# Rescheduling of the attention kernel's T splits, first score block and batch tail, with the key bias of the first block moved to the Vector engine

A Trainium2 kernel in raw Bass, reviewed for correctness before it was run.

## The reference

~~~python
import numpy as np
import jax
import jax.numpy as jnp
def _softmax(x, axis=-1):
    return jax.nn.softmax(x, axis=axis)
def _gelu(x):
    return jax.nn.gelu(x, approximate=True)
def _silu(x):
    return jax.nn.silu(x)
def _sigmoid(x):
    return jax.nn.sigmoid(x)
def _layernorm(x, axis=-1, eps=1e-5):
    m = jnp.mean(x, axis=axis, keepdims=True)
    v = jnp.var(x, axis=axis, keepdims=True)
    return (x - m) / jnp.sqrt(v + eps)
def _scatter_add(tgt, idx, src, axis=0):
    return tgt.at[idx].add(src)
def _segment_sum(src, seg, n):
    return jax.ops.segment_sum(src, seg, n)
kernel_name = 'mk_conv_seq_d1_conv_nchw512_abba49'
def setup_inputs(seed: int = 0):
    np.random.seed(seed)
    _w = jnp.asarray
    def _rec_inputs():
        import jax
        import jax.numpy as jnp
        _gk = jax.random.key(seed)
        x = 7.22e-05 + 1 * jax.random.normal(jax.random.fold_in(_gk, 1), (16, 512, 32, 32), jnp.float32)
        return x
    x = _rec_inputs()
    def _L0_conv_setup():
        import jax, jax.numpy as jnp
        import numpy as np
        import math
        B, C, H, W = (16, 512, 32, 32)
        GROUPS = 32
        EPS = 1e-05
        def group_norm(x, w, b):
            Bx, Cx, Hx, Wx = x.shape
            xg = x.reshape(Bx, GROUPS, Cx // GROUPS, Hx, Wx)
            mean = xg.mean(axis=(2, 3, 4), keepdims=True)
            var = xg.var(axis=(2, 3, 4), keepdims=True)
            xg = (xg - mean) * jax.lax.rsqrt(var + EPS)
            xn = xg.reshape(Bx, Cx, Hx, Wx)
            return xn * w[None, :, None, None] + b[None, :, None, None]
        key = jax.random.key(seed)
        ks = jax.random.split(key, 4)
        x = jax.random.normal(ks[0], (B, C, H, W), dtype=jnp.float32)
        gn_w = jnp.ones((C,), dtype=jnp.float32)
        gn_b = jnp.zeros((C,), dtype=jnp.float32)
        qkv_w = jax.random.normal(ks[1], (3 * C, C), dtype=jnp.float32) * (1.0 / math.sqrt(C))
        qkv_b = jnp.zeros((3 * C,), dtype=jnp.float32)
        out_w = jax.random.normal(ks[2], (C, C), dtype=jnp.float32) * (1.0 / math.sqrt(C))
        out_b = jnp.zeros((C,), dtype=jnp.float32)
        return {'x': x, 'gn_w': gn_w, 'gn_b': gn_b, 'qkv_w': qkv_w, 'qkv_b': qkv_b, 'out_w': out_w, 'out_b': out_b}
    _L0_conv_all = _L0_conv_setup()
    _L0_conv_in = {k: v for k, v in _L0_conv_all.items() if k in ('gn_w', 'gn_b', 'qkv_w', 'qkv_b', 'out_w', 'out_b', )}
    del _L0_conv_all
    return {
        "x": x,
        "L0_conv_gn_w": _L0_conv_in["gn_w"],
        "L0_conv_gn_b": _L0_conv_in["gn_b"],
        "L0_conv_qkv_w": _L0_conv_in["qkv_w"],
        "L0_conv_qkv_b": _L0_conv_in["qkv_b"],
        "L0_conv_out_w": _L0_conv_in["out_w"],
        "L0_conv_out_b": _L0_conv_in["out_b"],
    }
def reference(x, L0_conv_gn_w, L0_conv_gn_b, L0_conv_qkv_w, L0_conv_qkv_b, L0_conv_out_w, L0_conv_out_b):
    import jax
    import jax.numpy as jnp
    def _L0_conv_ref(x, gn_w, gn_b, qkv_w, qkv_b, out_w, out_b):
        import jax, jax.numpy as jnp
        import numpy as np
        import math
        B, C, H, W = (16, 512, 32, 32)
        GROUPS = 32
        EPS = 1e-05
        def group_norm(x, w, b):
            Bx, Cx, Hx, Wx = x.shape
            xg = x.reshape(Bx, GROUPS, Cx // GROUPS, Hx, Wx)
            mean = xg.mean(axis=(2, 3, 4), keepdims=True)
            var = xg.var(axis=(2, 3, 4), keepdims=True)
            xg = (xg - mean) * jax.lax.rsqrt(var + EPS)
            xn = xg.reshape(Bx, Cx, Hx, Wx)
            return xn * w[None, :, None, None] + b[None, :, None, None]
        Bx, Cx, Hx, Wx = x.shape
        N = Hx * Wx
        h = group_norm(x, gn_w, gn_b)
        hf = h.reshape(Bx, Cx, N)
        qkv = jnp.einsum('oc,bcn->bon', qkv_w, hf) + qkv_b[None, :, None]
        q, k, v = jnp.split(qkv, 3, axis=1)
        q = q.transpose(0, 2, 1)
        v = v.transpose(0, 2, 1)
        scale = 1.0 / math.sqrt(Cx)
        attn = jnp.einsum('bnc,bcm->bnm', q, k) * scale
        attn = jax.nn.softmax(attn, axis=-1)
        o = jnp.einsum('bnm,bmc->bnc', attn, v)
        o = o.transpose(0, 2, 1)
        o = jnp.einsum('oc,bcn->bon', out_w, o) + out_b[None, :, None]
        return x + o.reshape(Bx, Cx, Hx, Wx)
    def _gn(v, G=32, eps=1e-5):
        B_, C_, H_, W_ = v.shape
        g = v.reshape(B_, G, C_ // G, H_, W_)
        m = jnp.mean(g, axis=(2, 3, 4), keepdims=True)
        s = jnp.var(g, axis=(2, 3, 4), keepdims=True)
        return ((g - m) / jnp.sqrt(s + eps)).reshape(v.shape)
    def _ln_c(v, eps=1e-6):
        m = jnp.mean(v, axis=1, keepdims=True)
        s = jnp.var(v, axis=1, keepdims=True)
        return (v - m) / jnp.sqrt(s + eps)
    def _ln_t(v, eps=1e-5):
        m = jnp.mean(v, axis=-1, keepdims=True)
        s = jnp.var(v, axis=-1, keepdims=True)
        return (v - m) / jnp.sqrt(s + eps)
    def _to_tokens(v):
        B_, C_, H_, W_ = v.shape
        return v.reshape(B_, C_, H_ * W_).transpose(0, 2, 1)
    def _from_tokens(t, like):
        B_, C_, H_, W_ = like.shape
        return t.transpose(0, 2, 1).reshape(B_, C_, H_, W_)
    x = _L0_conv_ref(x, L0_conv_gn_w, L0_conv_gn_b, L0_conv_qkv_w, L0_conv_qkv_b, L0_conv_out_w, L0_conv_out_b)
    return x
_drawn_inputs = setup_inputs
def setup_inputs(seed=0):
    import zlib
    import numpy as np
    out = dict(_drawn_inputs(seed))
    spreads = {'L0_conv_gn_w': (1.0, 0.6),
     'L0_conv_gn_b': (0.0, 0.1),
     'L0_conv_qkv_b': (0.0, 0.1),
     'L0_conv_out_b': (0.0, 0.1)}
    factors = {}
    for name, (base, spread) in spreads.items():
        noise = np.random.default_rng([zlib.crc32(name.encode()), seed]).standard_normal(out[name].shape)
        drawn = base * np.exp(spread * noise) if base else spread * noise
        out[name] = jnp.asarray(drawn.astype(out[name].dtype))
    for name, factor in factors.items():
        out[name] = (out[name] * factor).astype(out[name].dtype)
    return out
~~~

## The kernel before

This version passed the check below.

Parts that the change does not touch are left out, as marked.

~~~python
from contextlib import ExitStack
import numpy as np
import concourse.bass as bass
from concourse import mybir
FP32 = mybir.dt.float32
FP32R = mybir.dt.float32r
ALU = mybir.AluOpType
ACT = mybir.ActivationFunctionType
AX = mybir.AxisListType
P = 128
B, C, H, W = 16, 512, 32, 32
N = H * W
GROUPS = 32
EPS = 1e-5
SCALE = 1.0 / float(C) ** 0.5
CT = C // P
MT = N // P
HALF = 512
NB = N // HALF
DMA = 16
T0, S0, V0, A0, UNITS = 0, 8, 36, 44, 52
T_ORDER = [(0, 1), (1, 1), (2, 1), (3, 1), (0, 0), (1, 0), (2, 0), (3, 0)]
A22, S1, A11, S2, S3, A12, S4 = range(7)
PRODUCTS = [(A11, "b11"), (A12, "b21"), (S1, "t1"), (S2, "t2"), (S3, "t3"), (A22, "t4"), (S4, "b22")]
P_A11, P_A12, P_S1, P_S2, P_S3, P_A22, P_S4 = range(7)
T_SUM = {S1: (1, 2), S2: (3, 5), S3: (4, 6), S4: (7, 8)}
BQ, BK, BV, GW, GB, BO = (CT * i for i in range(6))
def attention_kernel(nc, x, wq, wk, wv, wo_t, cols, block_avg, out):
    x_v = x.rearrange("b (k p) n -> b p k n", p=P)
    out_v = out.rearrange("b (k p) n -> b p k n", p=P)
    w_v = [[w.rearrange("(k p) n -> p k n", p=P) for w in pair] for pair in ((wk, wq), (wv, wo_t))]
    ctx = ExitStack()
    with ctx:
        def sb(name, shape, dt=FP32):
            return ctx.enter_context(nc.sbuf_tensor(name, shape, dt))
        def sem(name):
            return ctx.enter_context(nc.semaphore(name))
# ... lines 38 to 63 left out
        stats_d = nc.dram_tensor("stats_d", (C, NB * 6), FP32).ap()
        pair_d = nc.dram_tensor("pair_d", (C, 2), FP32).ap()
        sum_row, inv_row = (nc.dram_tensor(n, (NB, HALF), FP32).ap() for n in ("sum_row", "inv_row"))
        bias_row = nc.dram_tensor("bias_row", (1, N), FP32).ap()
        ring = ctx.enter_context(nc.psum_tensor("ring", [P, 8, HALF], FP32))
# ... lines 69 to 81 left out
        def moving(t_h, t_r, name, kk):
            if name[0] == "t":
                return t_r[:, 2 * (int(name[1]) - 1) + kk, :]
            kb, half = int(name[1]) - 1, int(name[2]) - 1
            return t_h[:, 2 * kb + kk, half * HALF:(half + 1) * HALF]
        def v_part(t, m):
            return t[:, 8 + m, :]
        def p_tiles(t, nb, m, count=1):
            at = 16 * nb + m
            return t[:, at:at + count, :]
        def t_bank(b, j):
            return (j + 1) % 8 if b == 0 else j
        u_bank = [4, 5, 6, 0]
        s_col = sem("cols_loaded")
        s_avg = sem("avg_loaded")
        s_w = [[sem(f"weights{w}_loaded{k}") for k in range(CT)] for w in range(2)]
        s_x = [sem(f"x_loaded{k}") for k in range(CT)]
        s_ones, s_half, s_warm = sem("ones_set"), sem("minus_half_set"), sem("elementwise_ready")
        s_whi = [sem(f"weights{w}_hi_done") for w in range(2)]
        s_wlo = [sem(f"weights{w}_lo_done") for w in range(2)]
        s_rows = [sem(f"rows_weighted{w}") for w in range(2)]
# ... lines 103 to 138 left out
        NORM, GSTEP = 8, 4
# ... lines 140 to 144 left out
        def _(sp):
# ... lines 146 to 156 left out
            def key_bias(b):
# ... lines 158 to 160 left out
                if b > 0:
                    sp.wait_ge(s_kb, b)
                with nc.allow_non_contiguous_dma(reason="1024 numbers"):
                    sp.dma_start(key_raw[:, :], bias_row[0, :].rearrange("(m p) -> p m", p=P)).then_inc(s_bias_in, DMA)
# ... lines 165 to 174 left out
            def own_sums(b, nb):
                sp.wait_ge(s_allsum, b * 2 + nb + 1)
                sp.dma_start(sum_row[nb:nb + 1, :], stage[0:1, 8 * nb + 1, :]).then_inc(s_sum_out, DMA)
                sp.wait_ge(s_sum_out, (b * 2 + nb + 1) * DMA)
                sp.dma_start(own_sum[:, :], sum_row[nb, :].rearrange("(p f) -> p f", p=P)).then_inc(s_sum_in, DMA)
# ... lines 180 to 207 left out
        def _(pe):
# ... lines 209 to 218 left out
            def product_step(w, k, banks, between=None):
                pe.wait_ge(s_wlo[w], k + 1)
                for i in range(CT):
                    cs = slice(i * P, (i + 1) * P)
                    if w == 1 and k == 0 and i == CT - 1:
                        pe.wait_ge(s_prod_lo[0], 1)
                    if i == 2 and between:
                        between()
# ... lines 227 to 239 left out
            for k in range(CT):
                product_step(0, k, range(CT), first_mean if k == CT - 1 else None)
            pe.wait_ge(s_norm, 4)
            nc.tensor.matmul(ps_var, avg[:, :], spread[:, :], start=True, stop=True).then_inc(s_var, 1)
            for k in range(CT):
                product_step(1, k, u_bank, first_vectors if k == CT - 1 else None)
            def t_bank_free(b, j):
                if b > 0:
                    pe.wait_ge(s_scaled, (b - 1) * 8 + j + 1)
                elif j < 3:
                    pe.wait_ge(s_prod_lo[0], CT)
                elif j < 6:
                    pe.wait_ge(s_prod_lo[1], j - 2)
                elif j == 6:
                    pe.wait_ge(s_vec_sb, 3)
                else:
                    pe.wait_ge(s_prod_lo[1], CT)
            def t_bank_read(b, bank):
                j = [t_bank(b, j) for j in range(8)].index(bank)
                if j < 2:
                    pe.wait_ge(s_a21, b * 2 + j + 1)
                else:
                    pe.wait_ge(s_tsum, b * 8 + (1, 2, 4, 6, 7, 8)[j - 2])
            def t_units(b):
                for j, (i, half) in enumerate(T_ORDER):
                    here, cs = slice(half * HALF, (half + 1) * HALF), slice(i * P, (i + 1) * P)
# ... lines 266 to 270 left out
                    for k in range(CT):
                        if j == 0:
                            pe.wait_ge(s_hlo, b * CT + k + 1)
                        a = three(at, g_hi[:, k, cs], g_lo[:, k, cs], h_hi[:, k, here], h_lo[:, k, here],
                                  k == 0, k == CT - 1)
                    a.then_inc(s_unit, 1)
            def score_products(b):
                for p, (a, name) in enumerate(PRODUCTS):
                    own_bank = p in (P_A12, P_S1, P_S4)
                    for i in range(CT):
                        cs = slice(i * P, (i + 1) * P)
                        if i == 0:
                            pe.wait_ge(s_tlo, b * 14 + 2 * a + 2)
                            if name[0] == "t":
                                pe.wait_ge(s_hplo, b * 4 + int(name[1]))
                        if p in (P_A11, P_A12):
                            t_bank_read(b, 4 * own_bank + i)
                        elif p == P_S1:
                            pe.wait_ge(s_c11, b * 4 + i + 1)
                        elif p == P_S2:
                            pe.wait_ge(s_p1, b * 4 + i + 1)
                        elif p == P_S3:
                            pe.wait_ge(s_p2, b * 4 + i + 1)
                        elif p == P_A22:
                            pe.wait_ge(s_p3, b * 4 + i + 1)
                        else:
# ... lines 297 to 299 left out
                        for kk in range(2):
                            m = three(at, t_part(r_hi, a, kk)[:, cs], t_part(r_lo, a, kk)[:, cs],
                                      moving(h_hi, r_hi, name, kk), moving(h_lo, r_lo, name, kk),
                                      opens and kk == 0, kk == 1, not opens)
                        m.then_inc(s_unit, 1)
            def v_units(b):
                for m in range(MT):
# ... lines 307 to 311 left out
                    if b == 0 and m == 0:
                        pe.wait_ge(s_prod_lo[1], CT)
                    for k in range(CT):
                        a = three(ring[:, m, :], h_hi[:, k, ms], h_lo[:, k, ms], u_hi[:, k, :], u_lo[:, k, :],
                                  k == 0, k == CT - 1)
                    a.then_inc(s_unit, 1)
            def output_units(b, nb):
                for c in range(CT):
                    cs = slice(c * P, (c + 1) * P)
                    pe.wait_ge(s_vlo, b * 8 + CT * nb + c + 1)
                    for m in range(MT):
# ... lines 323 to 326 left out
                        a = three(ring[:, CT * nb + c, :], v_part(v_hi_all, m)[:, cs], v_part(v_lo_all, m)[:, cs],
                                  p_tiles(r_hi, nb, m)[:, 0, :], p_tiles(r_lo, nb, m)[:, 0, :], m == 0, m == MT - 1)
                    a.then_inc(s_unit, 1)
            v_hi_all, v_lo_all = r_hi, r_lo
            for b in range(B):
# ... lines 332 to 337 left out
        def _(act):
            def weight_part(w, k):
                act.wait_ge(s_w[w][k], 2 * DMA)
                nc.scalar.activation(w_hi[w][:, 2 * k:2 * k + 2, :], raw[w][:, 2 * k:2 * k + 2, :],
                                     ACT.Copy).then_inc(s_whi[w], 1)
            def product_part(w, i, dst, src):
                act.wait_ge(s_prod[w], i + 1)
                nc.scalar.activation(dst[:, i, :], src, ACT.Identity).then_inc(s_prod_hi[w], 1)
            def h_hi_part(k):
                nc.scalar.activation(h_hi[:, k, :], xs[:, k, :], ACT.Identity, bias=h_bias[:, k:k + 1],
# ... lines 348 to 351 left out
            def h_combined_part(b, c):
                act.wait_ge(s_hsum, b * 4 + c + 1)
                nc.scalar.activation(r_hi[:, 2 * c:2 * c + 2, :], stage[:, 8 + 2 * c:10 + 2 * c, :],
                                     ACT.Copy).then_inc(s_hphi, 1)
            def wq_wk_rows(k):
                act.wait_ge(s_wlo[0], k + 1)
                for side, bias in ((0, BQ), (1, BK)):
                    rows = raw[0][:, 2 * k + side, :]
                    nc.scalar.activation(rows, rows, ACT.Identity,
                                         scale=col[:, bias + k:bias + k + 1]).then_inc(s_rows[0], 1)
            def first_full(k):
                act.wait_ge(s_rows_sum[0], DMA)
                if k == CT - 1:
                    act.wait_ge(s_vec, 2)
                h_full_part(k, s_first[k])
            for k in range(CT):
                weight_part(0, k)
            act.wait_ge(s_col, DMA)
            for k in (0, 2, 1, 3):
                wq_wk_rows(k)
# ... lines 372 to 375 left out
            weight_part(1, 2)
            act.wait_ge(s_norm, NORM)
            h_hi_part(0)
            h_hi_part(1)
# ... lines 380 to 389 left out
            for c in range(CT):
                h_combined_part(0, c)
            act.wait_ge(s_vec_sb, 2)
            def copy_a21(b, kk):
                act.wait_ge(s_unit, b * UNITS + T0 + kk + 1)
                if kk == 0:
                    act.wait_ge(s_dot, (b + 1) * CT)
                nc.scalar.activation(stage[:, t_full["a21"] + kk, :], ring[:, t_bank(b, kk), :], ACT.Identity,
                                     bias=t_bias[:, kk:kk + 1]).then_inc(s_a21, 1)
            def t_direct_part(b, a, kk):
                j = {A22: 2, A11: 4, A12: 6}[a] + kk
                i = T_ORDER[j][0]
                act.wait_ge(s_unit, b * UNITS + T0 + j + 1)
                nc.scalar.activation(t_part(r_hi, a, kk), ring[:, t_bank(b, j), :], ACT.Identity,
                                     bias=t_bias[:, i:i + 1]).then_inc(s_thi, 1)
            def t_sum_part(b, a, kk):
                act.wait_ge(s_tsum, b * 8 + T_SUM[a][kk])
                nc.scalar.activation(t_part(r_hi, a, kk), stage[:, t_full[a] + kk, :], ACT.Copy).then_inc(s_thi, 1)
            def copy_scores(b, p, i, m, to, done):
                act.wait_ge(s_unit, b * UNITS + S0 + 4 * p + i + 1)
                nc.scalar.activation(stage[:, to, :], ring[:, i, :], ACT.Identity,
                                     bias=keybias[:, m:m + 1]).then_inc(done, 1)
            def shift_input(b, k):
                if b == 0 and k == 0:
                    act.wait_ge(s_vec_sb, 3)
                nc.scalar.activation(xs[:, k, :], xs[:, k, :], ACT.Identity,
                                     bias=out_bias[:, k:k + 1]).then_inc(s_shifted, 1)
            def exponential(b, nb, q):
                act.wait_ge(s_sub, b * 8 + nb * CT + q + 1)
                here = stage[:, 8 * nb + 2 * q:8 * nb + 2 * q + 2, :]
                nc.scalar.activation(here, here, ACT.Exp, scale=SCALE).then_inc(s_exp, 1)
            def p_part(b, nb, q):
                act.wait_ge(s_exp, b * 8 + nb * CT + q + 1)
                if nb == 0 and q == 0:
                    act.wait_ge(s_unit, b * UNITS + V0)
                nc.scalar.activation(p_tiles(r_hi, nb, 2 * q, 2), stage[:, 8 * nb + 2 * q:8 * nb + 2 * q + 2, :],
                                     ACT.Copy).then_inc(s_phi, 1)
            def v_hi_part(b, m):
                act.wait_ge(s_unit, b * UNITS + V0 + m + 1)
                nc.scalar.activation(v_part(r_hi, m), ring[:, m, :], ACT.Identity).then_inc(s_vhi, 1)
            for b in range(B):
                copy_a21(b, 0)
                copy_a21(b, 1)
                for kk in range(2):
                    t_direct_part(b, A22, kk)
                for kk in range(2):
                    t_sum_part(b, S1, kk)
                for kk in range(2):
                    t_direct_part(b, A11, kk)
                for a in (S2, S3):
                    for kk in range(2):
                        t_sum_part(b, a, kk)
                for kk in range(2):
                    t_direct_part(b, A12, kk)
                for kk in range(2):
                    t_sum_part(b, S4, kk)
                act.wait_ge(s_kb, b + 1)
                for i in range(CT):
                    copy_scores(b, P_A11, i, i, i, s_p1)
                for k in range(CT):
                    shift_input(b, k)
                act.wait_ge(s_tlo, (b + 1) * 14)
                for i in range(CT):
                    copy_scores(b, P_S2, i, i, 8 + i, s_p2)
                for i in range(CT):
                    copy_scores(b, P_S3, i, CT + i, 12 + i, s_p3)
                for i in range(CT):
                    copy_scores(b, P_A22, i, CT + i, CT + i, s_c21)
                exponential(b, 0, 0)
                p_part(b, 0, 0)
                exponential(b, 0, 1)
                v_hi_part(b, 0)
                p_part(b, 0, 1)
                exponential(b, 0, 2)
                v_hi_part(b, 1)
                p_part(b, 0, 2)
                exponential(b, 0, 3)
                v_hi_part(b, 2)
                p_part(b, 0, 3)
                v_hi_part(b, 3)
                v_hi_part(b, 4)
                v_hi_part(b, 5)
                exponential(b, 1, 0)
                p_part(b, 1, 0)
                v_hi_part(b, 6)
                v_hi_part(b, 7)
                for q in range(1, CT):
                    exponential(b, 1, q)
                    p_part(b, 1, q)
                if b + 1 < B:
                    act.wait_ge(s_affine, (b + 1) * 3)
                    act.wait_ge(s_unit, b * UNITS + A0)
                    for k in range(CT):
                        if k == 0:
                            act.wait_ge(s_sum_out, (b * 2 + 1) * DMA)
                        h_full_part(k, s_hf)
                        h_hi_part(k)
                    for c in range(CT):
                        if c == 0:
                            act.wait_ge(s_unit, b * UNITS + A0 + CT)
                        h_combined_part(b + 1, c)
        @block.gpsimd
        def _(pool):
            nc.gpsimd.memset(minus_half[:, :], -0.5).then_inc(s_half, 1)
            pool.wait_ge(s_half, 1)
            nc.gpsimd.tensor_tensor(rstd[:, :], minus_half[:, :], minus_half[:, :], ALU.add).then_inc(s_warm, 1)
            def rows(w, k):
                return raw[0][:, 2 * k:2 * k + 2, :] if w == 0 else wo_rows[k][:, :]
            def add_rows(w):
                sides = 2 - w
                pool.wait_ge(s_rows[w], 2 * sides)
                nc.gpsimd.dma_start(rows(w, 2), rows(w, 0), accum_op=ALU.add).then_inc(s_even[w], DMA)
                pool.wait_ge(s_rows[w], 4 * sides)
                nc.gpsimd.dma_start(rows(w, 3), rows(w, 1), accum_op=ALU.add).then_inc(s_odd[w], DMA)
            def sum_rows(w):
                pool.wait_ge(s_even[w], DMA)
                pool.wait_ge(s_odd[w], DMA)
                nc.gpsimd.dma_start(rows(w, 3), rows(w, 2), accum_op=ALU.add).then_inc(s_rows_sum[w], DMA)
            add_rows(0)
            pool.wait_ge(s_warm, 1)
# ... lines 510 to 514 left out
            def key_dot_all(b):
                lone_wait(pool, s_dot, (b + 1) * CT)
                nc.gpsimd.partition_all_reduce(h_full[:, 1, :], h_full[:, 0, :], P,
                                               bass.bass_isa.ReduceOp.add).then_inc(s_dotall, 1)
            def max_all(b, nb):
                lone_wait(pool, s_rmax[nb], (b + 1) * 7)
# ... lines 521 to 524 left out
            def sum_all(b, nb):
                lone_wait(pool, s_tree, b * 6 + nb * 3 + 3)
                nc.gpsimd.partition_all_reduce(stage[:, 8 * nb + 1, :], stage[:, 8 * nb, :], P,
                                               bass.bass_isa.ReduceOp.add).then_inc(s_allsum, 1)
            def add_output(b, nb, c):
                n = b * 8 + nb * CT + c
# ... lines 531 to 534 left out
                nc.gpsimd.dma_start(out_v[b, :, c, here], scaled[n % 3][:, :],
                                    accum_op=ALU.add).then_inc(s_added[n % 3], DMA)
            pool.wait_ge(s_bb, 2)
            nc.gpsimd.partition_all_reduce(bqk[:, :], bb_sum[:, :], P, bass.bass_isa.ReduceOp.add).then_inc(s_bqk, 1)
            key_dot_all(0)
            for b in range(B):
# ... lines 541 to 555 left out
        def _(dve):
# ... lines 557 to 559 left out
            dve.wait_ge(s_bb, 1)
            nc.vector.tensor_reduce(bb_sum[:, :], bb[:, :], AX.X, ALU.add).then_inc(s_bb, 1)
            def weight_rest(w, k):
                dve.wait_ge(s_whi[w], k + 1)
# ... lines 564 to 566 left out
            def product_rest(w, i, dst_lo, dst_hi, src):
                dve.wait_ge(s_prod_hi[w], i + 1)
                nc.vector.tensor_tensor(dst_lo[:, i, :], src, dst_hi[:, i, :].bitcast(FP32),
                                        ALU.subtract).then_inc(s_prod_lo[w], 1)
            def stats_part(n, q):
                k, half = q // NB, q % NB
# ... lines 573 to 579 left out
            def first_about_mean():
# ... lines 581 to 585 left out
                dve.wait_ge(s_norm, 3)
                nc.vector.tensor_tensor(spread[:, :], shift[:, :], mv[:, :, 1], ALU.add).then_inc(s_norm, 1)
            def first_variance():
                dve.wait_ge(s_var, 1)
                nc.vector.tensor_scalar(veps[:, :], ps_var, EPS, None, ALU.add).then_inc(s_norm, 1)
            def first_affine():
                dve.wait_ge(s_rstd, 1)
# ... lines 593 to 596 left out
                nc.vector.tensor_tensor(h_bias[:, :], col[:, GB:GB + CT], shift[:, :], ALU.subtract).then_inc(s_norm, 1)
            def h_rest(n, k):
                if n == 0:
                    dve.wait_ge(s_first[k], 1)
# ... lines 601 to 603 left out
                nc.vector.tensor_tensor(h_lo[:, k, :], h_full[:, k, :], h_hi[:, k, :].bitcast(FP32),
                                        ALU.subtract).then_inc(s_hlo, 1)
            def h_combined(n):
                f = h_part_full
                if n == 0:
# ... lines 609 to 618 left out
                dve.wait_ge(s_hsum, n * 4 + 2)
                nc.vector.tensor_tensor(f["t4"], h_pair(1, 0), f["t2"], ALU.add).then_inc(s_hsum, 1)
            def h_combined_rest(n, c):
                dve.wait_ge(s_hphi, n * 4 + c + 1)
                nc.vector.tensor_tensor(r_lo[:, 2 * c:2 * c + 2, :], stage[:, 8 + 2 * c:10 + 2 * c, :],
                                        r_hi[:, 2 * c:2 * c + 2, :].bitcast(FP32), ALU.subtract).then_inc(s_hplo, 1)
            def key_dot(n, k):
                acc = h_full[:, 0, :]
                if k == 0:
                    dve.wait_ge(s_hsum, n * 4 + 4)
                    dve.wait_ge(s_hlo, (n + 1) * CT)
                    a = nc.vector.tensor_scalar(acc, acc, k_dir[:, 0:1], None, ALU.mult)
                else:
                    dve.wait_ge(s_dot, n * CT + k)
                    a = nc.vector.scalar_tensor_tensor(acc, h_full[:, k, :], k_dir[:, k:k + 1], acc, ALU.mult,
                                                       ALU.add)
                a.then_inc(s_dot, 1)
            def key_bias(n):
                dve.wait_ge(s_bias_in, (n + 1) * DMA)
                nc.vector.tensor_scalar(keybias[:, :], key_raw[:, :], bqk[:, :], None, ALU.add).then_inc(s_kb, 1)
            def first_full(k):
                dve.wait_ge(s_even[0], DMA)
                dve.wait_ge(s_odd[0], DMA)
                dve.wait_ge(s_norm, NORM)
                nc.vector.tensor_scalar(h_full[:, k, :], xs[:, k, :], h_scale[:, k:k + 1], h_bias[:, k:k + 1],
                                        ALU.mult, ALU.add).then_inc(s_first[k], 1)
            for k in range(CT):
                weight_rest(0, k)
# ... lines 647 to 659 left out
            weight_rest(1, 3)
            h_rest(0, 1)
            for i in range(1, CT):
                product_rest(0, i, g_lo, g_hi, ring[:, i, :])
            h_rest(0, 2)
            h_rest(0, 3)
            dve.wait_ge(s_vec, 2)
            nc.vector.tensor_copy(k_dir[:, :], ps_kd).then_inc(s_vec_sb, 1)
            nc.vector.tensor_copy(t_bias[:, :], ps_tb).then_inc(s_vec_sb, 1)
            for i in range(CT):
                product_rest(1, i, u_lo, u_hi, ring[:, u_bank[i], :])
            h_combined(0)
            dve.wait_ge(s_vec_sb, 2)
            for k in range(CT):
                key_dot(0, k)
            dve.wait_ge(s_vec, 3)
            nc.vector.tensor_tensor(out_bias[:, :], ps_ob, col[:, BO:BO + CT], ALU.add).then_inc(s_vec_sb, 1)
            for c in range(CT):
                h_combined_rest(0, c)
            dve.wait_ge(s_bqk, 1)
            def t_direct_rest(b, a, kk):
                j = {A22: 2, A11: 4, A12: 6}[a] + kk
                i = T_ORDER[j][0]
                dve.wait_ge(s_thi, b * 14 + 2 * a + kk + 1)
                nc.vector.scalar_tensor_tensor(t_part(r_lo, a, kk), ring[:, t_bank(b, j), :], t_bias[:, i:i + 1],
                                               t_part(r_hi, a, kk).bitcast(FP32), ALU.add,
                                               ALU.subtract).then_inc(s_tlo, 1)
            def t_sum(b, a, kk):
                j = {S1: 2, S2: 4, S3: 4, S4: 6}[a] + kk
                i = T_ORDER[j][0]
                if a in (S1, S3):
                    dve.wait_ge(s_a21, b * 2 + kk + 1)
                    other = t_full["a21"]
                else:
                    summand = {S2: S1, S4: S2}[a]
                    dve.wait_ge(s_tsum, b * 8 + T_SUM[summand][kk])
                    other = t_full[summand]
                if kk == 0:
                    dve.wait_ge(s_hplo, (b + 1) * 4)
                nc.vector.scalar_tensor_tensor(stage[:, t_full[a] + kk, :], ring[:, t_bank(b, j), :], t_bias[:, i:i + 1],
                                               stage[:, other + kk, :], ALU.add,
                                               ALU.add if a in (S1, S4) else ALU.subtract).then_inc(s_tsum, 1)
            def t_sum_rest(b, a, kk):
                dve.wait_ge(s_thi, b * 14 + 2 * a + kk + 1)
                nc.vector.tensor_tensor(t_part(r_lo, a, kk), stage[:, t_full[a] + kk, :],
                                        t_part(r_hi, a, kk).bitcast(FP32), ALU.subtract).then_inc(s_tlo, 1)
            def add_scores(b, p, i, to, copied, done):
                dve.wait_ge(copied, b * 4 + i + 1)
                dve.wait_ge(s_unit, b * UNITS + S0 + 4 * p + i + 1)
                nc.vector.tensor_tensor(stage[:, to, :], stage[:, to, :], ring[:, CT + i, :], ALU.add).then_inc(done, 1)
            def max_step(b, nb, step, m, ready, count):
                dve.wait_ge(ready, count)
                first = stage[:, (0, 12)[nb], :]
                if step == 1 and b > 0:
                    dve.wait_ge(s_added[nb], (b * 8 - nb + 2) // 3 * DMA)
                if step > 1:
                    dve.wait_ge(s_rmax[nb], b * 7 + step - 1)
                    first = run_max[nb][:, :]
                nc.vector.tensor_tensor(run_max[nb][:, :], first, stage[:, 8 * nb + m, :], ALU.max).then_inc(s_rmax[nb], 1)
            def subtract_max(b, nb, q):
                if q == 0:
                    dve.wait_ge(s_allmax, b * 2 + nb + 1)
                here = stage[:, 8 * nb + 2 * q:8 * nb + 2 * q + 2, :]
                nc.vector.tensor_tensor(here, here, all_max[:, :].rearrange("p (o n) -> p o n", o=1).to_broadcast(
                    [P, 2, HALF]), ALU.subtract).then_inc(s_sub, 1)
            def p_rest(b, nb, q):
                dve.wait_ge(s_phi, b * 8 + nb * CT + q + 1)
                nc.vector.tensor_tensor(p_tiles(r_lo, nb, 2 * q, 2), stage[:, 8 * nb + 2 * q:8 * nb + 2 * q + 2, :],
                                        p_tiles(r_hi, nb, 2 * q, 2).bitcast(FP32), ALU.subtract).then_inc(s_plo, 1)
            def v_rest(b, m):
                dve.wait_ge(s_vhi, b * 8 + m + 1)
                nc.vector.tensor_tensor(v_part(r_lo, m), ring[:, m, :], v_part(r_hi, m).bitcast(FP32),
                                        ALU.subtract).then_inc(s_vlo, 1)
            def sum_tree(b, nb):
                at, e = b * 6 + nb * 3, 8 * nb
                dve.wait_ge(s_plo, b * 8 + nb * CT + CT)
                nc.vector.tensor_tensor(stage[:, e:e + 4, :], stage[:, e:e + 4, :], stage[:, e + 4:e + 8, :],
                                        ALU.add).then_inc(s_tree, 1)
                dve.wait_ge(s_tree, at + 1)
                nc.vector.tensor_tensor(stage[:, e:e + 2, :], stage[:, e:e + 2, :], stage[:, e + 2:e + 4, :],
                                        ALU.add).then_inc(s_tree, 1)
                dve.wait_ge(s_tree, at + 2)
                nc.vector.tensor_tensor(stage[:, e, :], stage[:, e, :], stage[:, e + 1, :], ALU.add).then_inc(s_tree, 1)
            def inverse(b, nb):
                dve.wait_ge(s_sum_in, (b * 2 + nb + 1) * DMA)
                if b + nb > 0:
                    dve.wait_ge(s_inv_out, (b * 2 + nb) * DMA)
                nc.vector.reciprocal(own_inv[:, :], own_sum[:, :]).then_inc(s_own, 1)
            def scale_output(b, nb, c):
                n = b * 8 + nb * CT + c
                dve.wait_ge(s_inv, (b * 2 + nb + 1) * DMA)
                dve.wait_ge(s_unit, b * UNITS + A0 + nb * CT + c + 1)
                if n >= 3:
                    dve.wait_ge(s_added[n % 3], n // 3 * DMA)
                nc.vector.tensor_tensor(scaled[n % 3][:, :], ring[:, CT * nb + c, :], inv[:, :],
                                        ALU.mult).then_inc(s_scaled, 1)
            def group_variance(n):
                at = (n - 1) * GSTEP
                dve.wait_ge(s_stats_in, n * DMA)
                nc.vector.bn_aggr(group_mv[:, :], of_group[:, :]).then_inc(s_gstep, 1)
                dve.wait_ge(s_gstep, at + 1)
                nc.vector.tensor_scalar(group_veps[:, :], group_mv[:, 1:2], EPS, None, ALU.add).then_inc(s_gstep, 1)
            def group_spread(n):
                channels = [GROUPS, C // GROUPS]
# ... lines 764 to 767 left out
                at = (n - 1) * 3
                dve.wait_ge(s_pair_in, n * DMA)
                nc.vector.tensor_tensor(h_scale[:, :], pair[:, :, 1], col[:, GW:GW + CT], ALU.mult).then_inc(s_affine, 1)
                dve.wait_ge(s_affine, at + 1)
                nc.vector.tensor_tensor(shift[:, :], h_scale[:, :], pair[:, :, 0], ALU.mult).then_inc(s_affine, 1)
                dve.wait_ge(s_affine, at + 2)
                nc.vector.tensor_tensor(h_bias[:, :], col[:, GB:GB + CT], shift[:, :], ALU.subtract).then_inc(s_affine, 1)
            for b in range(B):
                more = b + 1 < B
                for kk in range(2):
                    t_direct_rest(b, A22, kk)
                    t_sum(b, S1, kk)
                if b > 0:
                    scale_output(b - 1, 1, 3)
                for kk in range(2):
                    t_sum_rest(b, S1, kk)
                for kk in range(2):
                    t_direct_rest(b, A11, kk)
                    t_sum(b, S2, kk)
                    t_sum(b, S3, kk)
                for a in (S2, S3):
                    for kk in range(2):
                        t_sum_rest(b, a, kk)
                key_bias(b)
                for kk in range(2):
                    t_direct_rest(b, A12, kk)
                    t_sum(b, S4, kk)
                for kk in range(2):
                    t_sum_rest(b, S4, kk)
                for i in range(CT):
                    add_scores(b, P_A12, i, i, s_p1, s_c11)
                    if i > 0:
                        max_step(b, 0, i, i, s_c11, b * 4 + i + 1)
                if more:
                    for q in range(CT * NB):
                        stats_part(b + 1, q)
                for i in range(CT):
                    add_scores(b, P_S1, i, 12 + i, s_p3, s_c22)
                    if i > 0:
                        max_step(b, 1, i, CT + i, s_c22, b * 4 + i + 1)
                for i in range(CT):
                    max_step(b, 0, CT + i, CT + i, s_c21, b * 4 + i + 1)
                for i in range(CT):
                    add_scores(b, P_S4, i, 8 + i, s_p2, s_c12)
                    max_step(b, 1, CT + i, i, s_c12, b * 4 + i + 1)
                if more:
                    group_variance(b + 1)
                subtract_max(b, 0, 0)
                subtract_max(b, 0, 1)
                v_rest(b, 0)
                p_rest(b, 0, 0)
                subtract_max(b, 0, 2)
                v_rest(b, 1)
                p_rest(b, 0, 1)
                subtract_max(b, 0, 3)
                v_rest(b, 2)
                p_rest(b, 0, 2)
                v_rest(b, 3)
                p_rest(b, 0, 3)
                v_rest(b, 4)
                if more:
                    group_spread(b + 1)
                sum_tree(b, 0)
                v_rest(b, 5)
                subtract_max(b, 1, 0)
                subtract_max(b, 1, 1)
                v_rest(b, 6)
                v_rest(b, 7)
                if more:
                    affine_pair(b + 1)
                p_rest(b, 1, 0)
                subtract_max(b, 1, 2)
                p_rest(b, 1, 1)
                subtract_max(b, 1, 3)
                p_rest(b, 1, 2)
                p_rest(b, 1, 3)
                sum_tree(b, 1)
                inverse(b, 0)
                if more:
                    h_rest(b + 1, 0)
                scale_output(b, 0, 0)
                if more:
                    h_rest(b + 1, 1)
                scale_output(b, 0, 1)
                if more:
                    h_rest(b + 1, 2)
                    h_rest(b + 1, 3)
                scale_output(b, 0, 2)
                inverse(b, 1)
                if more:
                    h_combined(b + 1)
                scale_output(b, 0, 3)
                if more:
                    for k in range(CT):
                        key_dot(b + 1, k)
                scale_output(b, 1, 0)
                if more:
                    h_combined_rest(b + 1, 0)
                    h_combined_rest(b + 1, 1)
                scale_output(b, 1, 1)
                if more:
                    h_combined_rest(b + 1, 2)
                    h_combined_rest(b + 1, 3)
                scale_output(b, 1, 2)
            scale_output(B - 1, 1, 3)
def kernel(x, L0_conv_gn_w, L0_conv_gn_b, L0_conv_qkv_w, L0_conv_qkv_b, L0_conv_out_w, L0_conv_out_b):
    import concourse.bacc as bacc
    from concourse.bass_utils import run_bass_kernel_spmd
    rows = np.concatenate([np.asarray(a).reshape(-1, P) for a in
                           (L0_conv_qkv_b, L0_conv_gn_w, L0_conv_gn_b, L0_conv_out_b)])
    arrays = {
# ... lines 879 to 887 left out
    ins = [nc.dram_tensor(n, a.shape, mybir.dt.from_np(a.dtype), kind="ExternalInput").ap() for n, a in arrays.items()]
    out = nc.dram_tensor("out", (B, C, N), FP32, kind="ExternalOutput").ap()
# ... lines 890 to 893 left out
~~~

## The change

The change shortens stalls in each batch. The direct T parts are split before the summed ones, with a new `T_SPLIT` table for the counters, and batch 0 takes its T banks in an order that suits the weight products. The first score block is copied out without the key bias, which `add_first` adds on the Vector engine, so ScalarE no longer waits for the bias chain there. Softmax, group statistics and next-batch preparation are reordered so that ScalarE, VectorE and TensorE overlap more.

~~~diff
--- before.py
+++ after.py
@@ -23,8 +23,9 @@
 A22, S1, A11, S2, S3, A12, S4 = range(7)
 PRODUCTS = [(A11, "b11"), (A12, "b21"), (S1, "t1"), (S2, "t2"), (S3, "t3"), (A22, "t4"), (S4, "b22")]
 P_A11, P_A12, P_S1, P_S2, P_S3, P_A22, P_S4 = range(7)
 T_SUM = {S1: (1, 2), S2: (3, 5), S3: (4, 6), S4: (7, 8)}
+T_SPLIT = {A22: 0, A11: 2, A12: 4, S1: 6, S2: 8, S3: 10, S4: 12}
 BQ, BK, BV, GW, GB, BO = (CT * i for i in range(6))
 def attention_kernel(nc, x, wq, wk, wv, wo_t, cols, block_avg, out):
     x_v = x.rearrange("b (k p) n -> b p k n", p=P)
     out_v = out.rearrange("b (k p) n -> b p k n", p=P)
@@ -89,9 +90,9 @@
         def p_tiles(t, nb, m, count=1):
             at = 16 * nb + m
             return t[:, at:at + count, :]
         def t_bank(b, j):
-            return (j + 1) % 8 if b == 0 else j
+            return (1, 2, 3, 4, 0, 5, 6, 7)[j] if b == 0 else j
         u_bank = [4, 5, 6, 0]
         s_col = sem("cols_loaded")
         s_avg = sem("avg_loaded")
         s_w = [[sem(f"weights{w}_loaded{k}") for k in range(CT)] for w in range(2)]
@@ -247,14 +248,12 @@
                 if b > 0:
                     pe.wait_ge(s_scaled, (b - 1) * 8 + j + 1)
                 elif j < 3:
                     pe.wait_ge(s_prod_lo[0], CT)
-                elif j < 6:
-                    pe.wait_ge(s_prod_lo[1], j - 2)
-                elif j == 6:
+                elif j < 7:
+                    pe.wait_ge(s_prod_lo[1], (1, CT, 2, 3)[j - 3])
+                else:
                     pe.wait_ge(s_vec_sb, 3)
-                else:
-                    pe.wait_ge(s_prod_lo[1], CT)
             def t_bank_read(b, bank):
                 j = [t_bank(b, j) for j in range(8)].index(bank)
                 if j < 2:
                     pe.wait_ge(s_a21, b * 2 + j + 1)
@@ -279,9 +278,9 @@
                     own_bank = p in (P_A12, P_S1, P_S4)
                     for i in range(CT):
                         cs = slice(i * P, (i + 1) * P)
                         if i == 0:
-                            pe.wait_ge(s_tlo, b * 14 + 2 * a + 2)
+                            pe.wait_ge(s_tlo, b * 14 + T_SPLIT[a] + 2)
                             if name[0] == "t":
                                 pe.wait_ge(s_hplo, b * 4 + int(name[1]))
                         if p in (P_A11, P_A12):
                             t_bank_read(b, 4 * own_bank + i)
@@ -404,9 +403,13 @@
                                      bias=t_bias[:, i:i + 1]).then_inc(s_thi, 1)
             def t_sum_part(b, a, kk):
                 act.wait_ge(s_tsum, b * 8 + T_SUM[a][kk])
                 nc.scalar.activation(t_part(r_hi, a, kk), stage[:, t_full[a] + kk, :], ACT.Copy).then_inc(s_thi, 1)
+            def copy_first(b, i):
+                act.wait_ge(s_unit, b * UNITS + S0 + 4 * P_A11 + i + 1)
+                nc.scalar.activation(stage[:, i, :], ring[:, i, :], ACT.Identity).then_inc(s_p1, 1)
             def copy_scores(b, p, i, m, to, done):
+                act.wait_ge(s_kb, b + 1)
                 act.wait_ge(s_unit, b * UNITS + S0 + 4 * p + i + 1)
                 nc.scalar.activation(stage[:, to, :], ring[:, i, :], ACT.Identity,
                                      bias=keybias[:, m:m + 1]).then_inc(done, 1)
             def shift_input(b, k):
@@ -427,26 +430,24 @@
             def v_hi_part(b, m):
                 act.wait_ge(s_unit, b * UNITS + V0 + m + 1)
                 nc.scalar.activation(v_part(r_hi, m), ring[:, m, :], ACT.Identity).then_inc(s_vhi, 1)
             for b in range(B):
-                copy_a21(b, 0)
-                copy_a21(b, 1)
+                if b > 0:
+                    for kk in range(2):
+                        copy_a21(b, kk)
+                for a in (A22, A11):
+                    for kk in range(2):
+                        t_direct_part(b, a, kk)
+                if b == 0:
+                    for kk in range(2):
+                        copy_a21(b, kk)
                 for kk in range(2):
-                    t_direct_part(b, A22, kk)
-                for kk in range(2):
-                    t_sum_part(b, S1, kk)
-                for kk in range(2):
-                    t_direct_part(b, A11, kk)
-                for a in (S2, S3):
+                    t_direct_part(b, A12, kk)
+                for a in (S1, S2, S3, S4):
                     for kk in range(2):
                         t_sum_part(b, a, kk)
-                for kk in range(2):
-                    t_direct_part(b, A12, kk)
-                for kk in range(2):
-                    t_sum_part(b, S4, kk)
-                act.wait_ge(s_kb, b + 1)
-                for i in range(CT):
-                    copy_scores(b, P_A11, i, i, i, s_p1)
+                for i in range(CT):
+                    copy_first(b, i)
                 for k in range(CT):
                     shift_input(b, k)
                 act.wait_ge(s_tlo, (b + 1) * 14)
                 for i in range(CT):
@@ -468,15 +469,17 @@
                 p_part(b, 0, 3)
                 v_hi_part(b, 3)
                 v_hi_part(b, 4)
                 v_hi_part(b, 5)
-                exponential(b, 1, 0)
-                p_part(b, 1, 0)
-                v_hi_part(b, 6)
-                v_hi_part(b, 7)
-                for q in range(1, CT):
+                for q in range(2):
                     exponential(b, 1, q)
                     p_part(b, 1, q)
+                v_hi_part(b, 6)
+                exponential(b, 1, 2)
+                p_part(b, 1, 2)
+                v_hi_part(b, 7)
+                exponential(b, 1, 3)
+                p_part(b, 1, 3)
                 if b + 1 < B:
                     act.wait_ge(s_affine, (b + 1) * 3)
                     act.wait_ge(s_unit, b * UNITS + A0)
                     for k in range(CT):
@@ -633,8 +636,10 @@
                     a = nc.vector.scalar_tensor_tensor(acc, h_full[:, k, :], k_dir[:, k:k + 1], acc, ALU.mult,
                                                        ALU.add)
                 a.then_inc(s_dot, 1)
             def key_bias(n):
+                if n == 0:
+                    dve.wait_ge(s_bqk, 1)
                 dve.wait_ge(s_bias_in, (n + 1) * DMA)
                 nc.vector.tensor_scalar(keybias[:, :], key_raw[:, :], bqk[:, :], None, ALU.add).then_inc(s_kb, 1)
             def first_full(k):
                 dve.wait_ge(s_even[0], DMA)
@@ -668,20 +673,19 @@
             nc.vector.tensor_copy(t_bias[:, :], ps_tb).then_inc(s_vec_sb, 1)
             for i in range(CT):
                 product_rest(1, i, u_lo, u_hi, ring[:, u_bank[i], :])
             h_combined(0)
+            for c in range(CT):
+                h_combined_rest(0, c)
             dve.wait_ge(s_vec_sb, 2)
             for k in range(CT):
                 key_dot(0, k)
             dve.wait_ge(s_vec, 3)
             nc.vector.tensor_tensor(out_bias[:, :], ps_ob, col[:, BO:BO + CT], ALU.add).then_inc(s_vec_sb, 1)
-            for c in range(CT):
-                h_combined_rest(0, c)
-            dve.wait_ge(s_bqk, 1)
             def t_direct_rest(b, a, kk):
                 j = {A22: 2, A11: 4, A12: 6}[a] + kk
                 i = T_ORDER[j][0]
-                dve.wait_ge(s_thi, b * 14 + 2 * a + kk + 1)
+                dve.wait_ge(s_thi, b * 14 + T_SPLIT[a] + kk + 1)
                 nc.vector.scalar_tensor_tensor(t_part(r_lo, a, kk), ring[:, t_bank(b, j), :], t_bias[:, i:i + 1],
                                                t_part(r_hi, a, kk).bitcast(FP32), ALU.add,
                                                ALU.subtract).then_inc(s_tlo, 1)
             def t_sum(b, a, kk):
@@ -699,11 +703,16 @@
                 nc.vector.scalar_tensor_tensor(stage[:, t_full[a] + kk, :], ring[:, t_bank(b, j), :], t_bias[:, i:i + 1],
                                                stage[:, other + kk, :], ALU.add,
                                                ALU.add if a in (S1, S4) else ALU.subtract).then_inc(s_tsum, 1)
             def t_sum_rest(b, a, kk):
-                dve.wait_ge(s_thi, b * 14 + 2 * a + kk + 1)
+                dve.wait_ge(s_thi, b * 14 + T_SPLIT[a] + kk + 1)
                 nc.vector.tensor_tensor(t_part(r_lo, a, kk), stage[:, t_full[a] + kk, :],
                                         t_part(r_hi, a, kk).bitcast(FP32), ALU.subtract).then_inc(s_tlo, 1)
+            def add_first(b, i):
+                dve.wait_ge(s_p1, b * 4 + i + 1)
+                dve.wait_ge(s_unit, b * UNITS + S0 + 4 * P_A12 + i + 1)
+                nc.vector.scalar_tensor_tensor(stage[:, i, :], ring[:, CT + i, :], keybias[:, i:i + 1], stage[:, i, :],
+                                               ALU.add, ALU.add).then_inc(s_c11, 1)
             def add_scores(b, p, i, to, copied, done):
                 dve.wait_ge(copied, b * 4 + i + 1)
                 dve.wait_ge(s_unit, b * UNITS + S0 + 4 * p + i + 1)
                 nc.vector.tensor_tensor(stage[:, to, :], stage[:, to, :], ring[:, CT + i, :], ALU.add).then_inc(done, 1)
@@ -773,30 +782,32 @@
                 dve.wait_ge(s_affine, at + 2)
                 nc.vector.tensor_tensor(h_bias[:, :], col[:, GB:GB + CT], shift[:, :], ALU.subtract).then_inc(s_affine, 1)
             for b in range(B):
                 more = b + 1 < B
+                if b == 0:
+                    for a in (A22, A11):
+                        for kk in range(2):
+                            t_direct_rest(b, a, kk)
                 for kk in range(2):
-                    t_direct_rest(b, A22, kk)
+                    if b > 0:
+                        t_direct_rest(b, A22, kk)
                     t_sum(b, S1, kk)
                 if b > 0:
                     scale_output(b - 1, 1, 3)
                 for kk in range(2):
-                    t_sum_rest(b, S1, kk)
-                for kk in range(2):
-                    t_direct_rest(b, A11, kk)
+                    if b > 0:
+                        t_direct_rest(b, A11, kk)
                     t_sum(b, S2, kk)
                     t_sum(b, S3, kk)
-                for a in (S2, S3):
+                for kk in range(2):
+                    t_direct_rest(b, A12, kk)
+                    t_sum(b, S4, kk)
+                for a in (S1, S2, S3, S4):
                     for kk in range(2):
                         t_sum_rest(b, a, kk)
                 key_bias(b)
-                for kk in range(2):
-                    t_direct_rest(b, A12, kk)
-                    t_sum(b, S4, kk)
-                for kk in range(2):
-                    t_sum_rest(b, S4, kk)
-                for i in range(CT):
-                    add_scores(b, P_A12, i, i, s_p1, s_c11)
+                for i in range(CT):
+                    add_first(b, i)
                     if i > 0:
                         max_step(b, 0, i, i, s_c11, b * 4 + i + 1)
                 if more:
                     for q in range(CT * NB):
@@ -806,13 +817,13 @@
                     if i > 0:
                         max_step(b, 1, i, CT + i, s_c22, b * 4 + i + 1)
                 for i in range(CT):
                     max_step(b, 0, CT + i, CT + i, s_c21, b * 4 + i + 1)
+                if more:
+                    group_variance(b + 1)
                 for i in range(CT):
                     add_scores(b, P_S4, i, 8 + i, s_p2, s_c12)
                     max_step(b, 1, CT + i, i, s_c12, b * 4 + i + 1)
-                if more:
-                    group_variance(b + 1)
                 subtract_max(b, 0, 0)
                 subtract_max(b, 0, 1)
                 v_rest(b, 0)
                 p_rest(b, 0, 0)
@@ -824,50 +835,45 @@
                 p_rest(b, 0, 2)
                 v_rest(b, 3)
                 p_rest(b, 0, 3)
                 v_rest(b, 4)
+                subtract_max(b, 1, 0)
+                subtract_max(b, 1, 1)
+                v_rest(b, 5)
+                subtract_max(b, 1, 2)
+                subtract_max(b, 1, 3)
+                v_rest(b, 6)
+                p_rest(b, 1, 0)
+                v_rest(b, 7)
                 if more:
                     group_spread(b + 1)
                 sum_tree(b, 0)
-                v_rest(b, 5)
-                subtract_max(b, 1, 0)
-                subtract_max(b, 1, 1)
-                v_rest(b, 6)
-                v_rest(b, 7)
+                p_rest(b, 1, 1)
+                p_rest(b, 1, 2)
+                p_rest(b, 1, 3)
                 if more:
                     affine_pair(b + 1)
-                p_rest(b, 1, 0)
-                subtract_max(b, 1, 2)
-                p_rest(b, 1, 1)
-                subtract_max(b, 1, 3)
-                p_rest(b, 1, 2)
-                p_rest(b, 1, 3)
                 sum_tree(b, 1)
+                if more:
+                    for k in range(CT - 1):
+                        h_rest(b + 1, k)
                 inverse(b, 0)
                 if more:
-                    h_rest(b + 1, 0)
-                scale_output(b, 0, 0)
-                if more:
-                    h_rest(b + 1, 1)
-                scale_output(b, 0, 1)
-                if more:
-                    h_rest(b + 1, 2)
                     h_rest(b + 1, 3)
-                scale_output(b, 0, 2)
+                    h_combined(b + 1)
+                for c in range(CT):
+                    scale_output(b, 0, c)
                 inverse(b, 1)
-                if more:
-                    h_combined(b + 1)
-                scale_output(b, 0, 3)
                 if more:
                     for k in range(CT):
                         key_dot(b + 1, k)
+                    h_combined_rest(b + 1, 0)
+                    h_combined_rest(b + 1, 1)
                 scale_output(b, 1, 0)
                 if more:
-                    h_combined_rest(b + 1, 0)
-                    h_combined_rest(b + 1, 1)
+                    h_combined_rest(b + 1, 2)
                 scale_output(b, 1, 1)
                 if more:
-                    h_combined_rest(b + 1, 2)
                     h_combined_rest(b + 1, 3)
                 scale_output(b, 1, 2)
             scale_output(B - 1, 1, 3)
 def kernel(x, L0_conv_gn_w, L0_conv_gn_b, L0_conv_qkv_w, L0_conv_qkv_b, L0_conv_out_w, L0_conv_out_b):
~~~

## The check

The check is the build for the chip, then a run in the instruction-level simulator with its race detector on. The run must end, and the outputs must be finite and agree with the reference within bounds. The ways it can end:

A. it passes
B. a data race: two accesses to the same memory (SBUF, PSUM or DRAM) that nothing orders, a PSUM bank conflict among them
C. a semaphore race: a wait that different increments can meet, or an increment or clear that is not ordered with a wait and can change what the wait sees
D. deadlock or hang: instructions wait on each other for ever, whether the build finds the cycle, the simulator stops, or the run times out
E. NaN or inf turns up in an output or on the way
F. wrong values: finite, but they differ from the reference by more than the check allows
G. a read of memory that was never written or still holds another tile's data, or an access out of bounds
H. the build refuses the kernel: no space, an operand or instruction that the hardware rules do not allow, or a check of the builder such as low-precision accumulation
I. the chip stops the program with an error

## The review, before the run

**Key bias and `stage[0..3]` (highest risk).** The old ScalarE stream had `act.wait_ge(s_kb, b + 1)` before its first score copy. The new `copy_first` waits only for `s_unit`. That wait carried two orderings.

1. `keybias` on VectorE.
   - `key_bias(b)` writes it with `.then_inc(s_kb, 1)`. The next VectorE instruction, `add_first(b, 0)`, reads `keybias[:, i:i + 1]` as a pointer scalar.
   - Its waits are `s_p1 >= 4b+1` and `s_unit >= 52b+8+4+1`. `s_p1` now comes from `copy_first`, whose own wait is only on PE units.
   - PE's waits for P_A11 and P_A12 are `s_tlo` at 14b+4 and 14b+6, plus `s_tsum` and `s_a21`. VectorE signals its share of those before `key_bias`.
   - No path leads from the `s_kb` increment to the read. Formerly ScalarE's wait gave it through `s_p1`.
   - The Trainium skill's VectorE page says program order does not make such a read safe, and measures a [P,1] scalar from the preceding op as stale.
   - The kernel elsewhere waits on its own engine's increments (`s_tree`, `s_dot`, `s_exp`, `s_vec_sb`). Here there is no `dve.wait_ge(s_kb, b + 1)`.

2. `stage[0..3]` against the key dot.
   - `h_full_part` waits `s_sum_out >= (b*2+1)*DMA`, a DMA that reads `stage[0:1, 1, :]`. So `h_full` evidently lies over `stage[0..7]`, although the declaration is left out.
   - Pool's `key_dot_all` reads `h_full[:, 0, :]` (tiles 0, 1) and writes `h_full[:, 1, :]` (tiles 2, 3). SP presumably sends that row to `bias_row`.
   - `copy_first` writes tiles 0..3. `s_kb`, through `s_dotall` and `s_bias_in`, showed that Pool and SP were done.
   - `copy_a21` waits for `s_dot`, which covers VectorE's accumulation but not Pool's reduction. In batch 0 no visible wait orders the two.

**`h_combined(b+1)` against the nb=1 sums.** It now precedes `inverse(b, 1)`, whose `s_sum_in >= (2b+2)*16` used to prove that `stage[9]` had been read. It writes tiles 8..15. Safety rests on a wait in the omitted lines after `if n == 0:`. This is doubtful but not decisive.

**T counters: safe.** ScalarE and VectorE both go A22, A11, A12, S1, S2, S3, S4, which matches 0, 2, 4, …, 12. PE's waits become 4, 6, 8, 10, 12, 2, 14 in product order. `T_SUM` still holds: S1, S1, S2, S3, S2, S3, S4, S4.

**Batch 0 banks: safe.** The order is 1,2,3,4,0,5,6,7. Banks 4, 0, 5, 6 hold u products 0, 3, 1, 2, matching waits 1, CT, 2, 3. Bank 7 waits for `s_vec_sb` 3. `t_bank_read` looks the bank up, so it follows the new map.

**Deadlock in the T phase: none.** In batch 0, A22 and A11 need only units 3 to 6. For b>0, A12 needs unit 8, which needs `scale_output(b-1,1,3)`; VectorE reaches that after A22 and S1 alone.

**Softmax tail: consistent.** `v_rest(6)` needs ScalarE past p_part(1,1). `v_rest(7)` needs it past p_part(1,2). The needed subtractions come earlier. `sum_tree(b,0)` waits for 4 of 5 ordered `s_plo` increments. `subtract_max(b,1,0)` now precedes `sum_tree(b,0)`, so Pool must run `max_all(b,1)` before `sum_all(b,0)`; its loop is not shown.

**Scaled buffers: safe.** The order of `scale_output` is unchanged, so `s_scaled` and `s_added` counts hold.

**Numerics and operands: safe.** (ring + bias) + stage equals the old sum up to rounding. The later blocks read the unbiased accumulating bank and add their own bias. `add_first` has one PSUM tensor input, which the skill's PSUM page allows.

**Least trust:** `copy_first` and `add_first`, neither of which is ordered after `s_kb`.

A 0.08, B 0.82, C 0.01, D 0.04, E 0.01, F 0.03, G 0.005, H 0.005, I 0.00

Forecast: B.

## The result

The version failed with a data race.

~~~text
RaceCondition: Single-core race (core 0)
WRITE(stage) without proper synchronization with prior op READ(stage) which is Pool instruction #17, but this WRITE is only synchronized with Pool instructions through #10.
Prior Instruction I-13727 :  PL PartitionAllReduce out=[dt.float32@stage_set+1024:[[8192, 128], [1, 1024]]] in=[dt.float32@stage_set:[[8192, 128], [1, 1024]]] isa_opcode=240 verify=True op_name=PartitionAllReduce _channels=128 _reduce_op=ReduceOp.add  update:S[key_dot_all]++1
Current Instruction I-11338 : ACT Activation wait:S[unit_done]>=9 out=[dt.float32@stage_set:[[8192, 128], [1, 512]]] in=[dt.float32@ring_set:[[4096, 128], [1, 512]], 0, 1, 0] func=ActivationFunctionType.Identity  update:S[first_product_copied]++1
~~~

## The repair

A later version passed the same check. Against the failing version:

~~~diff
--- before.py
+++ after.py
@@ -399,18 +399,19 @@
                 j = {A22: 2, A11: 4, A12: 6}[a] + kk
                 i = T_ORDER[j][0]
                 act.wait_ge(s_unit, b * UNITS + T0 + j + 1)
                 nc.scalar.activation(t_part(r_hi, a, kk), ring[:, t_bank(b, j), :], ACT.Identity,
                                      bias=t_bias[:, i:i + 1]).then_inc(s_thi, 1)
             def t_sum_part(b, a, kk):
                 act.wait_ge(s_tsum, b * 8 + T_SUM[a][kk])
                 nc.scalar.activation(t_part(r_hi, a, kk), stage[:, t_full[a] + kk, :], ACT.Copy).then_inc(s_thi, 1)
             def copy_first(b, i):
+                act.wait_ge(s_bias_out, (b + 1) * DMA)
                 act.wait_ge(s_unit, b * UNITS + S0 + 4 * P_A11 + i + 1)
                 nc.scalar.activation(stage[:, i, :], ring[:, i, :], ACT.Identity).then_inc(s_p1, 1)
             def copy_scores(b, p, i, m, to, done):
                 act.wait_ge(s_kb, b + 1)
                 act.wait_ge(s_unit, b * UNITS + S0 + 4 * p + i + 1)
                 nc.scalar.activation(stage[:, to, :], ring[:, i, :], ACT.Identity,
                                      bias=keybias[:, m:m + 1]).then_inc(done, 1)
             def shift_input(b, k):
                 if b == 0 and k == 0:
@@ -702,18 +703,20 @@
                     dve.wait_ge(s_hplo, (b + 1) * 4)
                 nc.vector.scalar_tensor_tensor(stage[:, t_full[a] + kk, :], ring[:, t_bank(b, j), :], t_bias[:, i:i + 1],
                                                stage[:, other + kk, :], ALU.add,
                                                ALU.add if a in (S1, S4) else ALU.subtract).then_inc(s_tsum, 1)
             def t_sum_rest(b, a, kk):
                 dve.wait_ge(s_thi, b * 14 + T_SPLIT[a] + kk + 1)
                 nc.vector.tensor_tensor(t_part(r_lo, a, kk), stage[:, t_full[a] + kk, :],
                                         t_part(r_hi, a, kk).bitcast(FP32), ALU.subtract).then_inc(s_tlo, 1)
             def add_first(b, i):
+                if i == 0:
+                    dve.wait_ge(s_kb, b + 1)
                 dve.wait_ge(s_p1, b * 4 + i + 1)
                 dve.wait_ge(s_unit, b * UNITS + S0 + 4 * P_A12 + i + 1)
                 nc.vector.scalar_tensor_tensor(stage[:, i, :], ring[:, CT + i, :], keybias[:, i:i + 1], stage[:, i, :],
                                                ALU.add, ALU.add).then_inc(s_c11, 1)
             def add_scores(b, p, i, to, copied, done):
                 dve.wait_ge(copied, b * 4 + i + 1)
                 dve.wait_ge(s_unit, b * UNITS + S0 + 4 * p + i + 1)
                 nc.vector.tensor_tensor(stage[:, to, :], stage[:, to, :], ring[:, CT + i, :], ALU.add).then_inc(done, 1)
             def max_step(b, nb, step, m, ready, count):
~~~

## Which parts matter

Each of these was run through the same check:

- only the part of the repair at lines 408 to 408 (from `act.wait_ge(s_unit, b * UNITS + S0 + 4 * P_A11 + i + 1)`) of the failing version: failed with a data race ("RaceCondition: Single-core race (core 0) / READ(keybias) without proper synchronization with prior op WRITE(keybias) which is DVE instruction #83, but this READ is only synchronized with DVE instructions through #74. / Prior Instruction I-14571 : DVE TensorScalarPtr wait:S[key_bias_spread]>=16 out=[dt.float32@keybias_set:[[8, 128], [1, 8]]] in=[dt.float32@key_raw_set:[[8, 128], [1, 8]], dt.float32@bqk_set:[[1, 128], [1, 1]]] op0=AluOpType.add reverse0=False op1=AluOpType.bypass reverse1=False apply_transpose=False is_tensor_scalar_addr=False is_scalar_te")
- only the part of the repair at lines 711 to 711 (from `dve.wait_ge(s_p1, b * 4 + i + 1)`) of the failing version: failed with a data race, as before

## Why

**The fault.** The change moved a wait in ScalarE's stream from before the first block's copies into the later `copy_scores`, and left two orderings without a carrier. The old stream ran `act.wait_ge(s_kb, b + 1)` before its first score copy. The new `copy_first` waits only for `s_unit` and then writes `stage[:, i, :]`.

**The reported race.**
- The current instruction waits `S[unit_done]>=9`. With b = 0, S0 = 8, P_A11 = 0 and i = 0, the wait is 0·52 + 8 + 0 + 0 + 1 = 9. It is `copy_first(0, 0)`, writing tile 0 of `stage`.
- The prior instruction increments `key_dot_all`. It must be `key_dot_all(0)`, because `key_dot_all(1)` needs `key_dot(1, …)`, which VectorE issues after `scale_output(0, 0, …)`, and that needs output units built from these score copies.
- Its input is `stage_set` from 0, 1024 elements, and its output starts at +1024. So `h_full[:, 0, :]` covers tiles 0 and 1, and `h_full[:, 1, :]` covers tiles 2 and 3.

ScalarE's nearest evidence about this chain is `act.wait_ge(s_dot, (b + 1) * CT)` in `copy_a21`. That shows VectorE has finished accumulating, which is what lets Pool start. It does not show that Pool has finished.

Unit 9 adds nothing. PE waits there for `s_tlo` 4 and, since bank 0 is j = 4 in batch 0, for `s_tsum` 4. ScalarE itself has waited for `s_tsum` 8. VectorE signals all of these before it reaches `key_bias(0)`. The old `s_kb` wait stood behind `s_bias_in`, and so, as far as the shown lines tell, behind the DMA of the reduced row.

**The second race.** `add_first` reads `keybias` with no wait on `s_kb`. With only the ScalarE part of the repair, the check failed on READ(keybias) against VectorE instruction #83, synchronized through #74. The printed writer waits `S[key_bias_spread]>=16`, which is `key_bias(0)`.

The printed text omits the reader. `add_first` is the only reader in the code shown without an `s_kb` wait. The gap fits it. The eight `t_sum_rest` calls stand just before `key_bias(0)`, so, counting only the operations, #74 is the last `t_sum` of S4. ScalarE had waited for that one (`s_tsum` 8), and `add_first` inherits it through `s_p1`.

**The repair.** Both waits are needed.
- `act.wait_ge(s_bias_out, (b + 1) * DMA)` in `copy_first` removes the first race. Run alone, it moved the failure on to `keybias`.
- `dve.wait_ge(s_kb, b + 1)` in `add_first` removes the second. Run alone, it left a data race "as before", since ScalarE's write comes earlier and is still unordered.

Together they passed. They cure the races rather than hide them: each makes the later access wait for completion of the chain that uses the bytes. ScalarE still no longer waits for `key_bias` itself before copying the first score block.

The repair left `T_SPLIT`, the batch 0 bank map, the reordered softmax tail, the moved `s_bqk` wait and the early `h_combined` as they were. The repaired version passed with them, so none of them needed a repair of its own.

**Not settled.** The increment of `s_bias_out` is on lines left out. Its name and its place in the repair suggest the DMA of the reduced row out of `stage`, issued after `s_dotall`. Whether that DMA's read also raced with the copies into tiles 2 and 3 was not reported. Batches after the first lack the same waits, but no run shows a report there.

## On a chip

Probably harmful. The Trainium skill's architecture page ("The Big Picture") says engines run in parallel with only semaphores between them and calls unsynchronized access to the same memory a real hazard, so ScalarE could overwrite the key dot product while Pool still reduces it, and its VectorE page measured a `[P,1]` scalar from the preceding op as stale when no semaphore intervened. No run here shows whether the timing on a chip would make either overlap happen.

## The review in hindsight

The review was right. The deciding step was to ask what the moved `act.wait_ge(s_kb, b + 1)` had ordered besides the bias operand of the copy. It named both places: the `keybias` read in `add_first`, and `copy_first` writing tiles that Pool's `key_dot_all` may still be using. Both appeared in runs, and the repair put a wait at each.

The aliasing of `h_full` and `stage` was inferred from the `s_sum_out` wait before `h_full_part`, since the declaration is left out. The tool text confirmed it for tiles 0 to 3, with both operands of the reduction in `stage_set`. The observation that `copy_a21` waits for `s_dot`, which covers VectorE's accumulation "but not Pool's reduction", is exactly the gap in the report.

It listed the `keybias` read first, while the checker met the ScalarE write first. `copy_first` comes before `add_first` through `s_p1`, so that order could have been read off the code.

## What to carry to other kernels

When a wait is removed or moved later because its value is no longer read there, list everything the wait also proved, including reads and writes of a buffer that shares bytes with the one written next. A semaphore that starts a stage does not show that the stage has finished. When a read moves to the engine that produces the value, it still needs to be ordered after the producing instruction, by a wait, such as one on that engine's own semaphore, or an explicit drain: here the same-engine read of `keybias` failed the check until it had such a wait.
